# A change to a kernel

A Trainium2 kernel in raw Bass. Each change is traced through the code before it is run; then its result is given, and at the end why.

## The inputs

From the reference program:

~~~python
kernel_name = 'mk_seq_postln_d1_jaxref_r8_36a04b'
_drawn_inputs = setup_inputs
def setup_inputs(seed: int=0):
    np.random.seed(seed)
    _w = jnp.asarray
    def _L0_attn_setup():
        import jax, jax.numpy as jnp
        import numpy as np
        B, S, D_IN = (2, 256, 128)
        D_OUT, H, WINDOW = (128, 16, 64)
        HD = D_OUT // H
        key = jax.random.key(seed)
        k1, k2, k3, k4 = jax.random.split(key, 4)
        scale_in = 1.0 / np.sqrt(D_IN)
        scale_out = 1.0 / np.sqrt(D_OUT)
        return {'x': jax.random.normal(k1, (B, S, D_IN), dtype=jnp.float32), 'w_qkv': jax.random.normal(k2, (3 * D_OUT, D_IN), dtype=jnp.float32) * scale_in, 'w_out': jax.random.normal(k3, (D_OUT, D_OUT), dtype=jnp.float32) * scale_out, 'b_out': jax.random.normal(k4, (D_OUT,), dtype=jnp.float32) * scale_out}
    _L0_attn_in = _L0_attn_setup()
    def _L0_ffn_setup():
        import jax, jax.numpy as jnp
        import numpy as np
        B, S, H = (2, 128, 128)
        DFF = 256
        E = 8
        TOPK = 2
        def _expert_ffn(x, w1, b1, w2, b2, wg, bg, w3, b3):
            x1 = jnp.einsum('bsh,hf->bsf', x, w1) + b1
            x2 = jnp.einsum('bsh,hf->bsf', x, w2) + b2
            z = x1 * x2
            s = jax.nn.silu(jnp.einsum('bsf,fg->bsg', z, wg) + bg)
            return jnp.einsum('bsg,gh->bsh', s, w3) + b3
        key = jax.random.key(seed)
        ks = jax.random.split(key, 12)
        sc = 0.02
        return {'x': jax.random.normal(ks[0], (B, S, H), jnp.float32), 'gate_w': jax.random.normal(ks[1], (H, E), jnp.float32) * sc, 'gate_b': jnp.zeros((E,), jnp.float32), 'w1': jax.random.normal(ks[2], (E, H, DFF), jnp.float32) * sc, 'b1': jnp.zeros((E, DFF), jnp.float32), 'w2': jax.random.normal(ks[3], (E, H, DFF), jnp.float32) * sc, 'b2': jnp.zeros((E, DFF), jnp.float32), 'wg': jax.random.normal(ks[4], (E, DFF, DFF), jnp.float32) * sc, 'bg': jnp.zeros((E, DFF), jnp.float32), 'w3': jax.random.normal(ks[5], (E, DFF, H), jnp.float32) * sc, 'b3': jnp.zeros((E, H), jnp.float32)}
    _L0_ffn_in = _L0_ffn_setup()
    _d = {'L0_attn_x': _L0_attn_in['x'], 'L0_attn_w_qkv': _L0_attn_in['w_qkv'], 'L0_attn_w_out': _L0_attn_in['w_out'], 'L0_attn_b_out': _L0_attn_in['b_out'], 'L0_ffn_gate_w': _L0_ffn_in['gate_w'], 'L0_ffn_gate_b': _L0_ffn_in['gate_b'], 'L0_ffn_w1': _L0_ffn_in['w1'], 'L0_ffn_b1': _L0_ffn_in['b1'], 'L0_ffn_w2': _L0_ffn_in['w2'], 'L0_ffn_b2': _L0_ffn_in['b2'], 'L0_ffn_wg': _L0_ffn_in['wg'], 'L0_ffn_bg': _L0_ffn_in['bg'], 'L0_ffn_w3': _L0_ffn_in['w3'], 'L0_ffn_b3': _L0_ffn_in['b3']}
    _x0 = _d['L0_attn_x']
    _d['L0_attn_x'] = jax.random.normal(jax.random.fold_in(jax.random.key(seed), 1), (4, 512, 128), dtype=_x0.dtype)
    del _x0
    return _d
def setup_inputs(seed=0):
    import zlib
    import numpy as np
    out = dict(_drawn_inputs(seed))
    spreads = {'L0_ffn_gate_b': (0.0, 0.1),
     'L0_ffn_b1': (0.0, 0.8),
     'L0_ffn_b2': (0.0, 0.8),
     'L0_ffn_bg': (0.0, 0.7),
     'L0_ffn_b3': (0.0, 0.8)}
    factors = {'L0_ffn_w1': 8.0, 'L0_ffn_w2': 8.0, 'L0_ffn_wg': 8.0, 'L0_ffn_w3': 4.668}
    for name, (base, spread) in spreads.items():
        noise = np.random.default_rng([zlib.crc32(name.encode()), seed]).standard_normal(out[name].shape)
        drawn = base * np.exp(spread * noise) if base else spread * noise
        out[name] = jnp.asarray(drawn.astype(out[name].dtype))
    for name, factor in factors.items():
        out[name] = (out[name] * factor).astype(out[name].dtype)
    return out
~~~

## The kernel

This version passes the check below. Parts that the changes do not touch are left out, as marked.

~~~python
from contextlib import ExitStack
import concourse.bass as bass
from concourse import mybir
F32 = mybir.dt.float32
F32R = mybir.dt.float32r
BF16 = mybir.dt.bfloat16
I32 = mybir.dt.int32
U32 = mybir.dt.uint32
ALU = mybir.AluOpType
ACT = mybir.ActivationFunctionType
AX_X = mybir.AxisListType.X
P = 128
HEADS = 16
HD = 8
WINDOW = 64
QT = 64
UNIT = 256
HALO = WINDOW
KEYS = UNIT + HALO
WIN = UNIT // QT
MASKED = -1.0e30
EPS = 1e-5
ROW = P + 2
def count(t, per, add):
    g, c = t
    return g * (4 * per) + (c * per + add)
def wait(eng, sem, value):
    if not (isinstance(value, int) and value <= 0):
        eng.wait_ge(sem, value)
def rounds(t, per):
    g, c = t
    return g * per + (c // 4 + 1) * per
def tile_count(n, per, add):
    g, c = n
    return g * (8 * per) + (c * per + add)
def tile_rounds(n, per):
    g, c = n
    return g * per + (c // 8 + 1) * per
# ... lines 39 to 45 left out
def later(t, d):
    return (t[0], t[1] + d)
def is_step(t, step):
    return isinstance(t[0], int) and t[1] == step
def moe_layer_program(nc, x, w_qkv, w_out, b_out, gate_w, gate_b, w1, b1, w2, b2, wg, bg, w3, b3, out):
    B, S, D = x.shape
    E, _, F = w1.shape
    TOKENS = B * S
    STEPS = TOKENS // P
    PER_BATCH = S // P
    UNITS = TOKENS // UNIT
    SCALE = float(HD) ** -0.5
    assert D == P and HEADS * HD == D and PER_BATCH == 4 and E == 8 == STEPS - 8 and F == 2 * P
    ASSIGNED = 2 * TOKENS
    TILES = ASSIGNED // P + E - 1
    REGION = TOKENS + P
    SPARE = E * REGION
    EARLY = STEPS - 4
    FULL = (2 * EARLY * P - E * (P - 1) + P - 1) // P
    REST = TILES - FULL
    NOWHERE = 1 << 20
    x_rows = x.rearrange("b s d -> (b s) d")
    out_tokens = out.rearrange("b s d -> (b s) d").rearrange("(p t) d -> p t d", p=P)
    q_scratch = nc.dram_tensor("q_scratch", (2, 2, P, UNIT), F32, kind="Internal").ap()
    k_scratch = nc.dram_tensor("k_scratch", (2, 2, P, KEYS), F32, kind="Internal").ap()
    routed = nc.dram_tensor("routed", (SPARE + P, ROW), F32, kind="Internal").ap()
    expert_out = nc.dram_tensor("expert_out", (ASSIGNED, D), F32, kind="Internal").ap()
    two_tokens = expert_out.rearrange("(p t k) d -> p t k d", p=P, k=2)
    with ExitStack() as ctx:
        def sb(name, shape, dt=F32):
            return ctx.enter_context(nc.sbuf_tensor(name, shape, dt))
        def sem(name):
            return ctx.enter_context(nc.semaphore(name))
        bank = [ctx.enter_context(nc.psum_tensor(f"bank{i}", [P, 512], F32)) for i in range(8)]
# ... lines 80 to 138 left out
        before = [sb(f"before{i}", [P, E], BF16) for i in range(2)]
# ... lines 140 to 286 left out
        FIRST = -3
# ... lines 288 to 295 left out
        def has(s, lo, hi):
            return s is None or lo <= s <= hi
# ... lines 298 to 317 left out
        def of_expert(w, e):
            part = w[:, bass.ds(e, 1)]
            return part.rearrange("p o a n -> p (o a n)") if len(part.shape) == 4 else part.rearrange("p o n -> p (o n)")
        def unit_at(t, d):
            g, c = t
            assert (c + d) % 2 == 0
            return g, (c + d) // 2
        def ucount(u, per, add):
            g, c = u
            return g * (2 * per) + (c * per + add)
        def pcount(u, per):
            g, c = u
            return g * per + (c // 2 + 1) * per
        POOL_PARTS = 2
        EARLY_LINKS, LATE_LINKS = 18, 14
# ... lines 333 to 337 left out
        def load_two(eng, q):
            eng.dma_start(y_two[:, 4 * q:4 * q + 4, :, :], two_tokens[:, 4 * q:4 * q + 4, :, :]).then_inc(two_loaded[q], 16)
        def store_keys(eng, i):
            return eng.dma_start(k_scratch[i].rearrange("w f n -> f w n"), k_parts[:, :, :].bitcast(F32))
# ... lines 342 to 345 left out
        def _(eng):
# ... lines 347 to 362 left out
            def slot(t, s):
                if t[1] % 2 == 0 and has(s, 0, STEPS - 6):
                    load_unit(unit_at(t, 4))
                if t[1] % 2 and has(s, -3, STEPS - 5):
                    u = unit_at(t, 3)
                    i = u[1] % 2
                    wait_apart(eng, wait_value, const_ready, stacked[i], pcount(later(u, -2), 192))
                    wait(eng, q_hi, ucount(u, 1, 1))
                    wait(eng, q_lo, ucount(u, 1, 1))
                    eng.dma_start(q_scratch[i].rearrange("w f n -> f w n"),
                                  q_parts[:, :, :].bitcast(F32)).then_inc(q_out, 16)
                if t[1] % 2 == 0 and has(s, -2, STEPS - 4):
                    u = unit_at(t, 2)
                    i = u[1] % 2
                    if s != -2:
                        wait(eng, k_hi, ucount(u, 1, 1))
                        wait(eng, k_lo, ucount(u, 1, 1))
                        store_keys(eng, i).then_inc(k_out, 16)
                    if s is None or s >= 2:
                        wait_apart(eng, wait_value, const_ready, t_filled, count(t, 4, 0))
                    else:
                        eng.wait_ge(zeros_ready[i], 1)
                    eng.wait_ge(q_out, ucount(u, 16, 16))
                    for part in range(8):
                        if s != -2 or part < 8 - POOL_PARTS:
                            stack_queries(eng, i, part).then_inc(stacked[i], 16)
                    if s != -2:
                        eng.wait_ge(k_out, ucount(u, 16, 16))
                        for part in range(4):
                            stack_keys(eng, i, part).then_inc(stacked[i], 16)
                if s == 3:
                    eng.wait_ge(const_ready, 1)
                    eng.dma_start(routed[SPARE:SPARE + P, :], pad[:, :]).then_inc(spare_written, 16)
                if s is None:
                    e = t[0] * 4 + (t[1] - 4)
                    for c, w in enumerate((w1, w2)):
                        eng.dma_start(w_up[:, bass.ds(e, 1), c, :],
                                      w[bass.ds(e, 1)].rearrange("e h f -> h e f")).then_inc(experts_loaded, 16)
                    for held, w in ((w_gate, wg), (w_down, w3)):
                        eng.dma_start(held[:, bass.ds(e, 1), :, :].rearrange("p e c n -> p (e c) n"),
                                      w[bass.ds(e, 1)].rearrange("e (c p) n -> p (e c) n", p=P)).then_inc(experts_loaded, 16)
                if has(s, 4, STEPS - 1):
                    v = later(t, -4)
                    wait_apart(eng, wait_value, const_ready, scattered[v[1] % 4], rounds(v, 32))
                    eng.nop().then_inc(rows_free[v[1] % 4], 1)
                if s is not None and STEPS - 4 <= s < STEPS:
                    held, b = ((b_up[:, :, 0, :], b1), (b_up[:, :, 1, :], b2), (b_gate[:, :, :], bg),
                               (b_down[:, :, :], b3))[s - STEPS + 4]
                    eng.dma_start(held, b.unsqueeze(0).broadcast_to([P, *b.shape])).then_inc(experts_loaded, 16)
            run_slots(eng, slot)
            eng.wait_ge(early_chain, EARLY_LINKS)
            for i in range(4):
                eng.wait_ge(scattered[i], 32 * EARLY // 4)
            def pad_ends():
                eng.wait_ge(pad_chain, 2)
# ... lines 418 to 553 left out
            def slot(t, s):
                if has(s, 4, STEPS):
                    scatter(later(t, -4))
                if s == -1:
                    eng.memset(q_stack[1][:, :, :, :].bitcast(F32), 0.0).then_inc(zeros_ready[1], 1)
                if s == 1:
                    eng.wait_ge(loaded, 16 * 4)
                    eng.tensor_tensor(x_all[:, :, :], x_all[:, :, :], bo[:, :].unsqueeze(1).to_broadcast([P, STEPS, P]),
                                      ALU.add).then_inc(xb_ready, 1)
                if t[1] % 2 == 0 and has(s, -2, STEPS - 4):
                    key_slots(unit_at(t, 2))
                if has(s, 3, STEPS + 2):
                    gap_of_two(later(t, -3))
                if s == -2:
                    eng.wait_ge(q_out, 16)
                    eng.wait_ge(zeros_ready[0], 1)
                    for part in range(8 - POOL_PARTS, 8):
                        stack_queries(eng, 0, part).then_inc(first_stacked, 16)
                    eng.wait_ge(first_stacked, 16 * POOL_PARTS)
                    eng.nop().then_inc(stacked[0], 16 * POOL_PARTS)
                if has(s, 2, STEPS + 1):
                    normalise(later(t, -2))
                if has(s, 3, STEPS + 2):
                    weights_of_two(later(t, -3))
# ... lines 578 to 624 left out
        def _(eng):
            eng.wait_ge(weights_T, 1)
            for c in range(2):
                eng.copy(wT[:, c, :].rearrange("p (d h g) -> p g h d", d=HD, h=4),
                         unit_bank[:, P * c:P * c + P].rearrange("p (g h d) -> p g h d", g=4, h=4)).then_inc(weights_ready, 1)
            eng.copy(wT[:, 2, :], unit_bank[:, 2 * P:3 * P]).then_inc(weights_ready, 1)
            eng.copy(woT[:, :], out_bank[:, 0:P]).then_inc(weights_ready, 1)
            eng.wait_ge(halo_ready, 1)
            eng.wait_ge(dve_const, 3)
            def tokens_T(u):
                i = u[1] % 2
                wait(eng, xT_made, ucount(u, 1, 1))
                wait(eng, k_made, ucount(u, 1, -1))
                wait(eng, v_made, ucount(u, 1, -1))
                wait(eng, xT_ready, ucount(u, 2, 0))
                eng.copy(xT[i][:, 0:HALO], xT[1 - i][:, UNIT:KEYS]).then_inc(xT_ready, 1)
                eng.copy(xT[i][:, HALO:KEYS], unit_bank[:, 0:UNIT]).then_inc(xT_ready, 1)
            def queries(u):
                i = u[1] % 2
                wait(eng, q_made, ucount(u, 1, 1))
                wait(eng, q_out, ucount(u, 16, 0))
                wait(eng, q_lo, ucount(u, 1, 0))
                wait(eng, halves_ready, ucount(u, 2, 0))
                eng.activation(q_parts[:, 0, :], unit_bank[:, 0:UNIT], ACT.Copy, scale=SCALE).then_inc(q_hi, 1)
                wait(eng, q_hi, ucount(u, 1, 1))
                wait(eng, s_filled, ucount(u, 8, -8))
                for half in range(2):
                    eng.activation(q_halves[i][:, :, half, :],
                                   q_parts[:, 0, :].bitcast(F32).rearrange("p (w q) -> p w q", w=WIN),
                                   ACT.Copy, scale=half_col[:, half:half + 1]).then_inc(halves_ready, 1)
            def keys(u):
                wait(eng, k_made, ucount(u, 1, 1))
                wait(eng, k_out, ucount(u, 16, 0))
                wait(eng, k_lo, ucount(u, 1, 0))
                wait(eng, slots_high, ucount(u, 1, 0))
                wait(eng, slots_low, ucount(u, 4, 0))
                eng.copy(k_parts[:, 0, :], unit_bank[:, 0:KEYS]).then_inc(k_hi, 1)
            def key_slots(u):
                i = u[1] % 2
                eng.wait_ge(k_hi, ucount(u, 1, 1))
                wait(eng, s_filled, ucount(u, 8, -8))
                for c in range(4):
                    eng.activation(k_slots[i][:, c, :], k_parts[:, 0, :].bitcast(F32), ACT.Copy,
                                   scale=slot_col[:, c:c + 1]).then_inc(slots_low, 1)
            def values(u):
                i = u[1] % 2
                wait(eng, v_made, ucount(u, 1, 1))
                wait(eng, o_filled, ucount(u, 2, -2))
                eng.copy(v_aug[i][:, :, :, :].rearrange("p w j (s n) -> p (w j) s n", s=3)[:, :, 0:3:2, :],
                         unit_bank[:, :].rearrange("p (w j s n) -> p (w j) s n", w=WIN, j=4, s=2)).then_inc(v_ready, 1)
            def exps(t, a):
                for h in range(2):
                    wait(eng, t_filled, count(t, 4, 2 * a + h + 1))
                    if h == 0:
                        wait(eng, o_filled, count(t, 1, -1))
                    eng.activation(probs[t[1] % 2][a][:, 512 * h:512 * h + 512], t_bank[h][:, :],
                                   ACT.Exp).then_inc(probs_ready, 1)
            def heads_T(t):
                wait(eng, oT_made, count(t, 1, 1))
                wait(eng, y_made, count(t, 1, 0))
                eng.copy(oT[:, :], out_bank[:, 0:P]).then_inc(oT_ready, 1)
            def copy_values(t):
                wait(eng, o_filled, count(t, 1, 1))
                wait(eng, o_turned, count(t, 1, 0))
                eng.copy(o_raw[:, :, :].rearrange("p i (a q) -> p a i q", a=2),
                         o_bank[:, :].rearrange("p (a i q) -> p a i q", a=2, i=4)).then_inc(o_copied, 1)
            def x1_T(t):
                wait(eng, x1T_made, count(t, 1, 1))
                wait(eng, logits_made, count(t, 1, 0))
                eng.copy(x1T[:, :], route_bank[:, 0:P]).then_inc(x1T_ready, 1)
            def gap_of_two(t):
                wait(eng, gap_ready, count(t, 1, 1))
                eng.activation(gap[:, 1:2], gap[:, 0:1], ACT.Exp).then_inc(gap_exp, 1)
            def slot(t, s):
                odd = t[1] % 2 and has(s, -3, STEPS - 5)
                if has(s, 0, STEPS - 1):
                    exps(t, 0)
                if has(s, 3, STEPS + 2):
                    x1_T(later(t, -3))
                if odd:
                    tokens_T(unit_at(t, 3))
                if t[1] % 2 == 0 and has(s, -2, STEPS - 4):
                    keys(unit_at(t, 2))
                if has(s, 2, STEPS + 1):
                    heads_T(later(t, -2))
                if has(s, 0, STEPS - 1):
                    exps(t, 1)
                if s == -2:
                    eng.wait_ge(k_lo, 1)
                    store_keys(eng, 0).then_inc(k_out, 16)
                if t[1] % 2 == 0 and has(s, -2, STEPS - 4):
                    key_slots(unit_at(t, 2))
                if s == -2:
                    eng.wait_ge(k_out, 16)
                    for part in range(4):
                        stack_keys(eng, 0, part).then_inc(stacked[0], 16)
                if t[1] % 2 == 0 and has(s, 0, STEPS - 2):
                    values(unit_at(t, 0))
                if odd:
                    queries(unit_at(t, 3))
                if has(s, 1, STEPS):
                    copy_values(later(t, -1))
                if has(s, 3, STEPS + 2):
                    gap_of_two(later(t, -3))
            run_slots(eng, slot)
            def piece(name):
                if name == "values":
                    x1_T((0, STEPS - 2))
                elif name == "project":
                    heads_T((0, STEPS - 1))
                    gap_of_two((0, STEPS - 2))
                elif name == "x1":
                    x1_T((0, STEPS - 1))
                elif name == "logits":
                    gap_of_two((0, STEPS - 1))
            def tile_slot(n, s):
                if has(s, -1, TILES - 2):
                    m = later(n, 1)
                    wait(eng, tile_xT_made, tile_count(m, 1, 1))
                    wait(eng, up_made, tile_count(m, 1, -1))
                    eng.copy(tile_xT[m[1] % 2][:, :], xt_bank[:, 0:P]).then_inc(tile_xT_ready, 1)
                if has(s, 3, TILES + 2):
                    m = later(n, -3)
                    wait(eng, actT_made, tile_count(m, 1, 1))
                    wait(eng, down_made, tile_count(m, 1, -1))
                    eng.copy(actT[m[1] % 2][:, :, :], at_bank[:, 0:F].rearrange("p (c n) -> p c n", c=2)).then_inc(actT_ready, 1)
                if has(s, 1, TILES):
                    m = later(n, -1)
                    wait(eng, zT_made, tile_count(m, 1, 1))
                    wait(eng, gate_made, tile_count(m, 1, -1))
                    eng.copy(zT[m[1] % 2][:, :, :], zt_bank[:, 0:F].rearrange("p (c n) -> p c n", c=2)).then_inc(zT_ready, 1)
                if has(s, 2, TILES + 1):
                    m = later(n, -2)
                    wait(eng, gate_ready, tile_count(m, 1, 1))
                    wait(eng, actT_made, tile_count(m, 1, -1))
                    eng.activation(act[m[1] % 2][:, :], gate_in[m[1] % 2][:, :], ACT.Silu).then_inc(act_ready, 1)
            run_end(piece, tile_slot)
            eng.wait_ge(all_sent, 1)
            for q in (1, 3):
                load_two(eng, q)
            for q in range(4):
                eng.wait_ge(bias_ready, q + 1)
                for t in range(4 * q, 4 * q + (4 if q < 3 else 2)):
                    eng.activation(out_all[:, t, :], total_all[:, t, :], ACT.Identity, bias=inv_all[:, 3, t:t + 1],
                                   scale=inv_all[:, 2, t:t + 1]).then_inc(out_ready, 1)
        @block.vector
        def _(eng):
            wait_value = eng.alloc_register("wait_value")
            eng.memset(xT[1][:, :], 0.0).then_inc(halo_ready, 1)
            eng.wait_ge(ident_ready, 1)
            eng.tensor_reduce(head_of[:, :], ident[:, :].rearrange("p (d f) -> p f d", d=HD), AX_X,
                              ALU.add).then_inc(dve_const, 1)
            eng.wait_ge(dve_const, 1)
            eng.tensor_reduce(half_col[:, :], head_of[:, :].rearrange("p (h s l) -> p s h l", h=4, s=2),
                              mybir.AxisListType.XY, ALU.add).then_inc(dve_const, 1)
            eng.tensor_reduce(slot_col[:, :].rearrange("p (l h) -> p l h", l=2),
                              head_of[:, :].rearrange("p (h s l) -> p l h s", h=4, s=2), AX_X,
                              ALU.add).then_inc(dve_const, 1)
            eng.memset(q_stack[0][:, :, :, :].bitcast(F32), 0.0).then_inc(zeros_ready[0], 1)
            def beside_maxima():
                eng.wait_ge(masks_ready, 1)
                for half in range(2):
                    r, o = slice(64 * half, 64 * half + 64), slice(64 - 64 * half, 128 - 64 * half)
                    eng.memset(shift_w[r, half, :, :].bitcast(F32), -1.0).then_inc(shift_const, 1)
                    eng.tensor_copy(shift_w[o, half, :, :], mask_f[o, :, :]).then_inc(shift_const, 1)
                    for a in range(2):
                        eng.tensor_copy(shift[a][half][o, :, :],
                                        delta[o, :].unsqueeze(1).to_broadcast([64, 8, QT])).then_inc(shift_const, 1)
                for i in range(2):
                    eng.memset(v_aug[i][:, :, :, 2 * HD:4 * HD], 1.0).then_inc(shift_const, 1)
            def find_top(t, a, h):
                if h == 0:
                    wait(eng, shift_ready, count(t, 4, 2 * a - 2))
                wait(eng, s_filled, count(t, 4, 2 * a + h + 1))
                eng.tensor_reduce(top[a][:, 4 * h:4 * h + 4],
                                  s_bank[h][:, :].rearrange("p (s k) -> p s k", s=4), AX_X,
                                  ALU.max).then_inc(s_read, 1)
            def spread_top(t, a, half):
                if half == 0:
                    wait(eng, t_filled, count(t, 4, 2 * a + 2 - 4))
                    eng.wait_ge(s_read, count(t, 4, 2 * a + 2))
                r = slice(64 * half, 64 * half + 64)
                eng.tensor_tensor(shift[a][half][r, :, :], top[a][r, :].unsqueeze(2).to_broadcast([64, 8, QT]),
                                  delta[r, :].unsqueeze(1).to_broadcast([64, 8, QT]),
                                  ALU.mult).then_inc(shift_ready, 1)
# ... lines 810 to 812 left out
            def denominators(t):
                wait(eng, o_turned, count(t, 1, 1))
                wait(eng, o_ready, count(t, 1, 0))
                eng.reciprocal(o_den[:, :, :], of_turned(3 * HD, P - HD)).then_inc(den_ready, 1)
            def divide(t):
                wait(eng, oT_made, count(t, 1, 0))
                eng.wait_ge(den_ready, count(t, 1, 1))
                eng.tensor_tensor(o_norm[:, :, :, :], of_turned(0, P + HD, [1, HD]),
                                  o_den[:, :, :].unsqueeze(3).to_broadcast([P, 4, 4, HD]), ALU.mult).then_inc(o_ready, 1)
            def residual(t):
                g, c = t
                if is_step(t, 0):
                    eng.wait_ge(xb_ready, 1)
                wait(eng, y_made, count(t, 1, 1))
                wait(eng, x1_ready, count(t, 2, 0))
                wait(eng, res_chain, count(t, 3, 0))
                xs = x_all[:, c, :] if isinstance(g, int) else x_all[:, bass.ds(g * 4 + c, 1), :].rearrange("p o d -> p (o d)")
                eng.tensor_tensor(res[:, :], out_bank[:, P:2 * P], xs, ALU.add).then_inc(res_chain, 1)
            def statistics(t):
                eng.wait_ge(res_chain, count(t, 3, 1))
                eng.bn_stats(stats[:, :], res[:, :]).then_inc(res_chain, 1)
            def mean_variance(t):
                wait_apart(eng, wait_value, const_ready, res_chain, count(t, 3, 2))
                eng.bn_aggr(mean_var[:, :], stats[:, :]).then_inc(res_chain, 1)
# ... lines 837 to 841 left out
            def split_keys(u):
                wait(eng, k_hi, ucount(u, 1, 1))
                eng.tensor_tensor(k_parts[:, 1, :], unit_bank[:, 0:KEYS], k_parts[:, 0, :].bitcast(F32),
                                  ALU.subtract).then_inc(k_lo, 1)
            def biased_logits(t):
                if is_step(t, 0):
                    eng.wait_ge(loaded, 16 * 4)
                    eng.wait_ge(const_ready, 1)
                wait(eng, logits_made, count(t, 1, 1))
                wait(eng, gap_ready, count(t, 1, 0))
                eng.tensor_tensor(logits[:, :], route_bank[:, P:P + E], gate_bias[:, :], ALU.add).then_inc(route_chain, 1)
            def best_logits(t):
                wait_apart(eng, wait_value, const_ready, route_chain, count(t, 5, 1))
                eng.max(best[:, :], logits[:, :]).then_inc(route_chain, 1)
            def best_experts(t):
                wait_apart(eng, wait_value, const_ready, route_chain, count(t, 5, 2))
                eng.max_index(best_at[:, :], best[:, :], logits[:, :]).then_inc(route_chain, 1)
            def mark_chosen(t):
                eng.wait_ge(route_chain, count(t, 5, 3))
                wait(eng, place_chain, count(t, 4, 0))
                eng.tensor_tensor(chosen[:, :, :], expert_iota[:, :].unsqueeze(1).to_broadcast([P, 2, E]),
                                  best_at[:, 0:2].unsqueeze(2).to_broadcast([P, 2, E]),
                                  ALU.is_equal).then_inc(route_chain, 1)
            def mark_picked(t):
                eng.wait_ge(route_chain, count(t, 5, 4))
                wait(eng, rank_made, count(t, 1, 0))
                wait(eng, before_ready, count(t, 1, 0))
                eng.tensor_tensor(picked[:, :], chosen[:, 0, :], chosen[:, 1, :], ALU.add).then_inc(route_chain, 1)
            def places_of_experts(t):
                i = t[1] % 2
                wait(eng, rank_made, count(t, 1, 1))
                eng.tensor_tensor(place_e[:, :], route_bank[:, P + E:P + 2 * E], expert_base[:, :], ALU.add).then_inc(place_chain, 1)
                eng.wait_ge(route_chain, count(t, 5, 5))
                eng.tensor_tensor(before[1 - i][:, :], before[i][:, :], picked[:, :], ALU.add).then_inc(before_ready, 1)
            def places_of_chosen(t):
                eng.wait_ge(place_chain, count(t, 4, 1))
                eng.tensor_tensor(place_2[:, :, :], chosen[:, :, :], place_e[:, :].unsqueeze(1).to_broadcast([P, 2, E]),
                                  ALU.mult).then_inc(place_chain, 1)
            def sum_places(t):
                eng.wait_ge(place_chain, count(t, 4, 2))
                eng.tensor_reduce(place_f[:, :], place_2[:, :, :], AX_X, ALU.add).then_inc(place_chain, 1)
            def whole_places(t):
                eng.wait_ge(place_chain, count(t, 4, 3))
                wait(eng, rows_free[t[1] % 4], rounds(t, 1))
                eng.tensor_copy(place[t[1] % 4][:, :], place_f[:, :]).then_inc(place_chain, 1)
            links = [0]
            def link(ins, chain):
                links[0] += 1
                ins.then_inc(chain, 1)
                eng.wait_ge(chain, links[0])
            def ends_of(counts, chain):
                link(eng.tensor_tensor(ends_2[:, :, :], upto[:, :, :], counts[:, :].unsqueeze(1).to_broadcast([1, E, E]), ALU.mult), chain)
                link(eng.tensor_reduce(ends[:, :], ends_2[:, :, :], AX_X, ALU.add), chain)
            def tiles_of(first, n, row0, chain):
                link(eng.tensor_tensor(passed[:, 0:n, :], ends[:, :].unsqueeze(1).to_broadcast([1, n, E]),
                                       tile_at[:, 0:n].unsqueeze(2).to_broadcast([1, n, E]), ALU.is_le), chain)
                link(eng.tensor_reduce(table_f[:, 0, 0:n], passed[:, 0:n, :], AX_X, ALU.add), chain)
                link(eng.tensor_tensor(jumps[:, 0:n, :], passed[:, 0:n, :], jump[:, :].unsqueeze(1).to_broadcast([1, n, E]), ALU.mult), chain)
                link(eng.tensor_reduce(table_f[:, 1, 0:n], jumps[:, 0:n, :], AX_X, ALU.add), chain)
                link(eng.tensor_tensor(table_f[:, 1, 0:n], table_f[:, 1, 0:n], row0, ALU.add), chain)
                link(eng.tensor_scalar(tile_expert[:, 4 + first:4 + first + n], table_f[:, 0, 0:n], float(E - 1), None, ALU.min), chain)
                link(eng.tensor_scalar(tile_row[:, first:first + n], table_f[:, 1, 0:n], float(SPARE), None, ALU.min), chain)
            def early_total():
                eng.wait_ge(totals_made, 1)
                link(eng.tensor_copy(total[:, :], route_bank[0:1, 2 * P:2 * P + E]), early_chain)
            def early_table():
                link(eng.tensor_tensor(need_16[:, :, :], total[:, :].unsqueeze(2).to_broadcast([1, E, 16]),
                                       full_steps[:, :].unsqueeze(1).to_broadcast([1, E, 16]), ALU.is_ge), early_chain)
                link(eng.tensor_reduce(need[:, :], need_16[:, :, :], AX_X, ALU.add), early_chain)
                ends_of(need, early_chain)
                link(eng.tensor_scalar(jump[:, :], need[:, :], -float(P), float(REGION), ALU.mult, ALU.add), early_chain)
                tiles_of(0, FULL, tile_row0[:, 0:FULL], early_chain)
                link(eng.tensor_scalar(taken_upto[:, 1:E + 1], ends[:, :], float(FULL), None, ALU.min), early_chain)
                link(eng.tensor_tensor(taken[:, 0:E], taken_upto[:, 1:E + 1], taken_upto[:, 0:E], ALU.subtract), early_chain)
                link(eng.tensor_tensor(taken_step[:, :], taken[:, 1:E + 1], taken[:, 0:E], ALU.subtract), early_chain)
                link(eng.tensor_scalar(taken_step[:, :], taken_step[:, :], float(P), float(REGION), ALU.mult, ALU.add), early_chain)
                link(eng.tensor_scalar(rest_row0[:, :], tile_at[:, 0:REST], taken[0:1, 0:1], float(P), ALU.add, ALU.mult), early_chain)
                assert links[0] == EARLY_LINKS
            def rest_needed():
                links[0] = 0
                eng.wait_ge(totals_made, 2)
                link(eng.tensor_copy(total[:, :], route_bank[0:1, P:P + E]), table_chain)
                eng.tensor_tensor(pad_f[:, :], total[:, :], expert_base[0:1, :], ALU.add).then_inc(pad_chain, 1)
                eng.wait_ge(pad_chain, 1)
                eng.tensor_copy(pad_row[:, :], pad_f[:, :]).then_inc(pad_chain, 1)
                link(eng.tensor_tensor(need_16[:, :, :], total[:, :].unsqueeze(2).to_broadcast([1, E, 16]),
                                       steps16[:, :].unsqueeze(1).to_broadcast([1, E, 16]), ALU.is_gt), table_chain)
                link(eng.tensor_reduce(need[:, :], need_16[:, :, :], AX_X, ALU.add), table_chain)
                link(eng.tensor_tensor(need[:, :], need[:, :], taken[:, 0:E], ALU.subtract), table_chain)
                ends_of(need, table_chain)
            def rest_table():
                link(eng.scalar_tensor_tensor(out=jump[:, :], in0=need[:, :], scalar=-float(P), in1=taken_step[:, :],
                                              op0=ALU.mult, op1=ALU.add), table_chain)
                tiles_of(FULL, REST, rest_row0[:, :], table_chain)
                assert links[0] == LATE_LINKS
            def slot(t, s):
                if s == EARLY + 3:
                    early_total()
                top_t, res_t, route_t = later(t, 1), later(t, -2), later(t, -3)
                find = has(s, -1, STEPS - 2)
                adds, routes = has(s, 2, STEPS + 1), has(s, 3, STEPS + 2)
                if find:
                    find_top(top_t, 0, 0)
                    find_top(top_t, 0, 1)
                if adds:
                    denominators(res_t)
                    divide(res_t)
                if find:
                    spread_top(top_t, 0, 0)
                    spread_top(top_t, 0, 1)
                if t[1] % 2 == 0 and has(s, -2, STEPS - 4):
                    split_keys(unit_at(t, 2))
                if s == -2:
                    beside_maxima()
                if routes:
                    biased_logits(route_t)
                    best_logits(route_t)
                if find:
                    find_top(top_t, 1, 0)
                if routes:
                    best_experts(route_t)
                if find:
                    find_top(top_t, 1, 1)
                if adds:
                    residual(res_t)
                if routes:
                    mark_chosen(route_t)
                if adds:
                    statistics(res_t)
                if routes:
                    mark_picked(route_t)
                if adds:
                    mean_variance(res_t)
                if find:
                    spread_top(top_t, 1, 0)
                    spread_top(top_t, 1, 1)
                if t[1] % 2 and has(s, -3, STEPS - 5):
                    split_queries(unit_at(t, 3))
                if routes:
                    places_of_experts(route_t)
                    places_of_chosen(route_t)
                if routes:
                    sum_places(route_t)
                if routes:
                    whole_places(route_t)
                if s == EARLY + 3:
                    early_table()
            run_slots(eng, slot)
            def route(t):
                biased_logits(t)
                best_logits(t)
                best_experts(t)
                mark_chosen(t)
                mark_picked(t)
            def places(t):
                places_of_experts(t)
                places_of_chosen(t)
                sum_places(t)
                whole_places(t)
            def piece(name):
                if name == "values":
                    denominators((0, STEPS - 1))
                    divide((0, STEPS - 1))
                elif name == "project":
                    route((0, STEPS - 2))
                elif name == "ranks":
                    residual((0, STEPS - 1))
                    statistics((0, STEPS - 1))
                    mean_variance((0, STEPS - 1))
                    places((0, STEPS - 2))
                elif name == "logits":
                    route((0, STEPS - 1))
                elif name == "places":
                    places((0, STEPS - 1))
                elif name == "totals":
                    rest_needed()
                elif name == "table":
                    rest_table()
            def tile_slot(n, s):
                e = experts_at(mybir.EngineType.DVE, n, s, (2, 0))
                if has(s, 4, TILES + 3):
                    m = later(n, -4)
                    wait(eng, down_made, tile_count(m, 1, 1))
                    wait(eng, base_ready, tile_count(m, 1, 1))
                    wait(eng, y_ready, tile_count(m, 1, 0))
                    eng.tensor_tensor(y_in[:, :], down_bank[:, 0:P], base[m[1] % 2][:, :], ALU.add).then_inc(down_read, 1)
                if 2 in e:
                    m = later(n, -2)
                    wait(eng, gate_made, tile_count(m, 1, 1))
                    wait(eng, act_ready, tile_count(m, 1, -1))
                    eng.tensor_tensor(gate_in[m[1] % 2][:, :], gate_bank[:, 0:F], of_expert(b_gate, e[2]),
                                      ALU.add).then_inc(gate_ready, 1)
                if has(s, 4, TILES + 3):
                    m = later(n, -4)
                    eng.wait_ge(down_read, tile_count(m, 1, 1))
                    eng.tensor_scalar(y[m[1] % 8][:, :], y_in[:, :], tile_x[m[1] % 8][:, P + 1:ROW], None,
                                      ALU.mult).then_inc(y_ready, 1)
                if 0 in e:
                    wait(eng, up_made, tile_count(n, 1, 1))
                    wait(eng, z_ready, tile_count(n, 1, 0))
                    eng.tensor_tensor(up[:, :, :].rearrange("p a n -> p (a n)"), up_bank[:, :], of_expert(b_up, e[0]),
                                      ALU.add).then_inc(up_ready, 1)
                    eng.wait_ge(up_ready, tile_count(n, 1, 1))
                    wait(eng, zT_made, tile_count(n, 1, -1))
                    eng.tensor_tensor(z[n[1] % 2][:, :], up[:, 0, :], up[:, 1, :], ALU.mult).then_inc(z_ready, 1)
            eng.wait_ge(experts_loaded, 16 * (4 * E + 4))
            run_end(piece, tile_slot)
            def shift_of_mean(q):
                t = slice(4 * q, 4 * q + 4)
                eng.wait_ge(inv_ready, q + 1)
                eng.scalar_tensor_tensor(out=inv_all[:, 3, t], in0=mean_all[:, t, 0], scalar=-1.0, in1=inv_all[:, 2, t],
# ... lines 1053 to 1072 left out
        def _(eng):
# ... lines 1074 to 1080 left out
            def tokens_T(u):
                g, c = u
                i = c % 2
                eng.wait_ge(x_loaded[i], pcount(u, 16))
                wait(eng, v_ready, ucount(u, 1, -1))
                wait(eng, k_lo, ucount(u, 1, 0))
                wait(eng, k_hi, ucount(u, 1, 0))
                for j in range(2):
                    ins = eng.transpose(unit_bank[:, P * j:P * j + P], x_unit[i][:, j, :], ident[:, :])
                ins.then_inc(xT_made, 1)
# ... lines 1091 to 1094 left out
            def keys(u):
                i = u[1] % 2
                wait(eng, q_hi, ucount(u, 1, 1))
                wait(eng, q_lo, ucount(u, 1, 1))
                eng.matmul(unit_bank[:, 0:KEYS], wT[:, 1, :], xT[i][:, :]).then_inc(k_made, 1)
# ... lines 1100 to 1106 left out
            def max_scores(t, a):
                i, w = (t[1] // 2) % 2, 2 * (t[1] % 2) + a
                first = int(t[1] % PER_BATCH == 0 and a == 0)
                u = (t[0], t[1] // 2)
                wait(eng, halves_ready, ucount(u, 2, 2))
                if is_step(t, 0):
                    eng.wait_ge(masks_ready, 1)
                for h in range(2):
                    if h == 0:
                        wait(eng, slots_low, ucount(u, 4, 4))
                    else:
                        wait(eng, slots_high, ucount(u, 1, 1))
                    wait(eng, s_read, count(t, 4, 2 * a + h - 1))
                    eng.matmul(s_bank[h][:, :], ident_b[:, :], mask_q[:, first:first + 1, :].to_broadcast([P, 4, P]),
                               start=True, stop=False)
                    eng.matmul(s_bank[h][:, :], q_halves[i][:, w, :, :],
                               k_slots[i][:, 4 * h:4 * h + 4, QT * w:QT * w + P],
                               start=False, stop=True).then_inc(s_filled, 1)
            def shifted_scores(t, a):
                i, w = (t[1] // 2) % 2, 2 * (t[1] % 2) + a
                first = int(t[1] % PER_BATCH == 0 and a == 0)
                u = (t[0], t[1] // 2)
                if is_step(t, 0):
                    eng.wait_ge(shift_const, 10)
                wait(eng, shift_ready, count(t, 4, 2 * a + 2))
                wait(eng, stacked[i], pcount(u, 192))
                for h in range(2):
                    wait(eng, probs_ready, count(t, 4, 2 * a + h - 1))
                    for l in range(2):
                        grp = 2 * h + l
                        eng.matmul(t_bank[h][:, 256 * l:256 * l + 256], k_stack[i][:, grp, QT * w:QT * w + P],
                                   q_stack[i][:, grp, :, QT * w:QT * w + QT], start=(l == 0), stop=False,
                                   skip_group_check=True)
                    eng.matmul(t_bank[h][:, :], shift_w[:, h, first, :], shift[a][h][:, :, :], start=False,
                               stop=True, skip_group_check=True).then_inc(t_filled, 1)
            def weighted_values(t, a):
                i, w = (t[1] // 2) % 2, 2 * (t[1] % 2) + a
                if a == 0:
                    wait(eng, v_ready, ucount((t[0], t[1] // 2), 1, 1))
                    wait(eng, o_copied, count(t, 1, 0))
                wait(eng, probs_ready, count(t, 4, 2 * a + 2))
                for pair in range(2):
                    for j in range(4):
                        c = (4 * j + 2 * pair) * QT
                        o = 256 * a + P * pair
                        ins = eng.matmul(o_bank[32 * j:32 * j + 32, o:o + P], v_aug[i][:, w, j, 2 * HD * pair:2 * HD * pair + 32],
                                         probs[t[1] % 2][a][:, c:c + P])
                if a == 1:
                    ins.then_inc(o_filled, 1)
            def turn_values(t):
                wait(eng, o_copied, count(t, 1, 1))
                wait_apart(eng, wait_value, const_ready, res_chain, count(t, 3, -2))
                for head in range(4):
                    ins = eng.transpose(out_bank[:, P * head:P * head + P], o_raw[:, head, :], ident[:, :])
                ins.then_inc(o_turned, 1)
            def heads_T(t):
                wait(eng, o_ready, count(t, 1, 1))
                eng.transpose(out_bank[:, 0:P], o_norm[:, :, :, :].rearrange("p j i d -> p (j i d)"),
                              ident[:, :]).then_inc(oT_made, 1)
            def project_out(t):
                wait(eng, oT_ready, count(t, 1, 1))
                eng.matmul(out_bank[:, P:2 * P], oT[:, :], woT[:, :]).then_inc(y_made, 1)
            def early_totals():
                eng.wait_ge(before_ready, EARLY)
                eng.wait_ge(place_chain, 4 * EARLY - 3)
                eng.matmul(route_bank[:, 2 * P:2 * P + E], ones_b[:, :], before[EARLY % 2][:, :]).then_inc(totals_made, 1)
            def x1_T(t):
                if is_step(t, EARLY):
                    early_totals()
                    eng.wait_ge(early_chain, 1)
                wait(eng, x1_ready, count(t, 2, 1))
                wait(eng, place_chain, count(t, 4, -3))
                eng.transpose(route_bank[:, 0:P], rows[t[1] % 4][:, 0, 0:P], ident[:, :]).then_inc(x1T_made, 1)
            def gate_logits(t):
                if is_step(t, 0):
                    eng.wait_ge(loaded, 16 * 4)
                    eng.wait_ge(const_ready, 1)
                wait(eng, x1T_ready, count(t, 1, 1))
                eng.matmul(route_bank[:, P:P + E], x1T[:, :], gate[:, :]).then_inc(logits_made, 1)
            def ranks(t):
                i = t[1] % 2
                wait(eng, route_chain, count(t, 5, 5))
                wait(eng, before_ready, count(t, 1, 0))
                eng.matmul(route_bank[:, P + E:P + 2 * E], below[:, :], picked[:, :], start=True, stop=False)
                eng.matmul(route_bank[:, P + E:P + 2 * E], ones_b[:, :], before[i][:, :], start=False, stop=True).then_inc(rank_made, 1)
            def slot(t, s):
                odd = t[1] % 2 and has(s, -3, STEPS - 5)
                if has(s, -1, STEPS - 2):
                    max_scores(later(t, 1), 0)
                if has(s, 2, STEPS + 1):
                    turn_values(later(t, -2))
                if has(s, 0, STEPS - 1):
                    shifted_scores(t, 0)
                if has(s, 3, STEPS + 2):
                    x1_T(later(t, -3))
                if odd:
                    tokens_T(unit_at(t, 3))
                if t[1] % 2 == 0 and has(s, -2, STEPS - 4):
                    keys(unit_at(t, 2))
                if has(s, 1, STEPS):
                    weighted_values(later(t, -1), 0)
                if has(s, 2, STEPS + 1):
                    heads_T(later(t, -2))
                if has(s, 3, STEPS + 2):
                    gate_logits(later(t, -3))
                if has(s, -1, STEPS - 2):
                    max_scores(later(t, 1), 1)
                if has(s, 2, STEPS + 1):
                    project_out(later(t, -2))
                if has(s, 0, STEPS - 1):
                    shifted_scores(t, 1)
                if t[1] % 2 == 0 and has(s, 0, STEPS - 2):
                    values(unit_at(t, 0), s == STEPS - 2)
                if odd:
                    queries(unit_at(t, 3))
                if has(s, 1, STEPS):
                    weighted_values(later(t, -1), 1)
                if has(s, 3, STEPS + 2):
                    ranks(later(t, -3))
            run_slots(eng, slot)
            def totals():
                eng.wait_ge(place_chain, 4 * STEPS)
                eng.wait_ge(before_ready, STEPS)
                eng.matmul(route_bank[:, P:P + E], ones_b[:, :], before[STEPS % 2][:, :]).then_inc(totals_made, 1)
            def piece(name):
                if name == "values":
                    turn_values((0, STEPS - 1))
                    x1_T((0, STEPS - 2))
                elif name == "project":
                    heads_T((0, STEPS - 1))
                    gate_logits((0, STEPS - 2))
                elif name == "ranks":
                    project_out((0, STEPS - 1))
                    ranks((0, STEPS - 2))
                elif name == "x1":
                    x1_T((0, STEPS - 1))
                elif name == "logits":
                    gate_logits((0, STEPS - 1))
                elif name == "places":
                    ranks((0, STEPS - 1))
                elif name == "totals":
                    totals()
            eng.wait_ge(s_read, 4 * STEPS)
            eng.wait_ge(probs_ready, 4 * STEPS)
            eng.wait_ge(v_ready, UNITS)
            eng.wait_ge(early_chain, EARLY_LINKS)
            eng.wait_ge(experts_loaded, 16 * (4 * E + 4))
            def tile_slot(n, s):
                if s == FULL:
                    eng.wait_ge(table_chain, LATE_LINKS)
                e = experts_at(mybir.EngineType.PE, n, s)
                if 4 in e:
                    m = later(n, -4)
                    wait(eng, actT_ready, tile_count(m, 1, 1))
                    wait(eng, down_read, tile_count(m, 1, 0))
                    for c in range(2):
                        ins = eng.matmul(down_bank[:, 0:P], actT[m[1] % 2][:, c, :],
                                         w_down[:, bass.ds(e[4], 1), c, :].rearrange("p o n -> p (o n)"),
                                         start=(c == 0), stop=(c == 1))
                    ins.then_inc(down_made, 1)
                if 2 in e:
                    m = later(n, -2)
                    wait(eng, zT_ready, tile_count(m, 1, 1))
                    wait(eng, gate_ready, tile_count(m, 1, 0))
                    for c in range(2):
                        ins = eng.matmul(gate_bank[:, 0:F], zT[m[1] % 2][:, c, :],
                                         w_gate[:, bass.ds(e[2], 1), c, :].rearrange("p o n -> p (o n)"),
                                         start=(c == 0), stop=(c == 1))
                    ins.then_inc(gate_made, 1)
                if has(s, -1, TILES - 2):
                    m = later(n, 1)
                    wait(eng, tile_loaded[m[1] % 8], tile_rounds(m, 16))
                    wait(eng, tile_xT_ready, tile_count(m, 1, 0))
                    eng.transpose(xt_bank[:, 0:P], tile_x[m[1] % 8][:, 0:P], ident[:, :]).then_inc(tile_xT_made, 1)
                if has(s, 3, TILES + 2):
                    m = later(n, -3)
                    wait(eng, act_ready, tile_count(m, 1, 1))
                    wait(eng, actT_ready, tile_count(m, 1, 0))
                    if s == 3:
                        eng.wait_ge(o_copied, STEPS)
                    for c in range(2):
                        ins = eng.transpose(at_bank[:, P * c:P * c + P], act[m[1] % 2][:, P * c:P * c + P], ident[:, :])
                    ins.then_inc(actT_made, 1)
                if has(s, 1, TILES):
                    m = later(n, -1)
                    wait(eng, z_ready, tile_count(m, 1, 1))
                    wait(eng, zT_ready, tile_count(m, 1, 0))
# ... lines 1294 to 1301 left out
_INS = ["L0_attn_x", "L0_attn_w_qkv", "L0_attn_w_out", "L0_attn_b_out", "L0_ffn_gate_w", "L0_ffn_gate_b",
        "L0_ffn_w1", "L0_ffn_b1", "L0_ffn_w2", "L0_ffn_b2", "L0_ffn_wg", "L0_ffn_bg", "L0_ffn_w3", "L0_ffn_b3"]
_OUTS = [((4, 512, 128), "float32")]
def kernel(**inputs):
# ... lines 1306 to 1311 left out
    for name in _INS:
        a = _np.ascontiguousarray(inputs[name])
        arrays[f"in_{name}_dram"] = a
        args.append(nc.dram_tensor(f"in_{name}_dram", a.shape, _mybir.dt.from_np(a.dtype), kind="ExternalInput").ap())
    for i, (shape, dtype) in enumerate(_OUTS):
        dt = _mybir.dt.from_np(_np.dtype(dtype))
        args.append(nc.dram_tensor(f"out_{i}_dram", shape, dt, kind="ExternalOutput").ap())
# ... lines 1319 to 1322 left out
~~~

## The check

Each version is built for the chip and then run in the instruction-level simulator with its race detector on. The run must end, and the outputs must be finite and agree with the reference within bounds. A version can fail by a data race, a semaphore race, a deadlock, NaN or inf, wrong values, a read of memory that it has not written, or a refusal by the build. The simulator fills memory that was never written with NaN and refuses most reads of bytes that still belong to an earlier tile. The race detector takes semaphore waits and drains, with what follows from them, as order. Queue order serves between TensorE's matmuls and transposes, except in the row-tile case below; on another engine it does not order a compute instruction's write after an earlier compute instruction's read, whatever the distance. It also counts as data races, when nothing orders them, two engines on one PSUM bank and 32-partition quadrant, reads included; two matmuls from different row tiles of one tiling mode into one bank and quadrant; and two Pool instructions in which different Q7 cores both read or both write the same 16 partitions, the cores being counted from each operand's start partition. A wait on an engine's compute instruction covers its earlier compute instructions. Most reads of SBUF or PSUM bytes last written under another tensor's name are refused, padding included.

## Change 1, to the kernel above

~~~diff
--- before.py
+++ after.py
@@ -699,14 +699,14 @@
                 odd = t[1] % 2 and has(s, -3, STEPS - 5)
                 if has(s, 0, STEPS - 1):
                     exps(t, 0)
-                if has(s, 3, STEPS + 2):
-                    x1_T(later(t, -3))
                 if odd:
                     tokens_T(unit_at(t, 3))
                 if t[1] % 2 == 0 and has(s, -2, STEPS - 4):
                     keys(unit_at(t, 2))
                 if has(s, 2, STEPS + 1):
                     heads_T(later(t, -2))
+                if has(s, 3, STEPS + 2):
+                    x1_T(later(t, -3))
                 if has(s, 0, STEPS - 1):
                     exps(t, 1)
                 if s == -2:
@@ -953,25 +953,23 @@
                     split_keys(unit_at(t, 2))
                 if s == -2:
                     beside_maxima()
-                if routes:
-                    biased_logits(route_t)
-                    best_logits(route_t)
                 if find:
                     find_top(top_t, 1, 0)
-                if routes:
-                    best_experts(route_t)
-                if find:
                     find_top(top_t, 1, 1)
                 if adds:
                     residual(res_t)
                 if routes:
-                    mark_chosen(route_t)
+                    biased_logits(route_t)
                 if adds:
                     statistics(res_t)
                 if routes:
-                    mark_picked(route_t)
+                    best_logits(route_t)
                 if adds:
                     mean_variance(res_t)
+                if routes:
+                    best_experts(route_t)
+                    mark_chosen(route_t)
+                    mark_picked(route_t)
                 if find:
                     spread_top(top_t, 1, 0)
                     spread_top(top_t, 1, 1)
@@ -1197,8 +1195,6 @@
                     turn_values(later(t, -2))
                 if has(s, 0, STEPS - 1):
                     shifted_scores(t, 0)
-                if has(s, 3, STEPS + 2):
-                    x1_T(later(t, -3))
                 if odd:
                     tokens_T(unit_at(t, 3))
                 if t[1] % 2 == 0 and has(s, -2, STEPS - 4):
@@ -1208,11 +1204,13 @@
                 if has(s, 2, STEPS + 1):
                     heads_T(later(t, -2))
                 if has(s, 3, STEPS + 2):
-                    gate_logits(later(t, -3))
+                    x1_T(later(t, -3))
                 if has(s, -1, STEPS - 2):
                     max_scores(later(t, 1), 1)
                 if has(s, 2, STEPS + 1):
                     project_out(later(t, -2))
+                if has(s, 3, STEPS + 2):
+                    gate_logits(later(t, -3))
                 if has(s, 0, STEPS - 1):
                     shifted_scores(t, 1)
                 if t[1] % 2 == 0 and has(s, 0, STEPS - 2):
~~~

### Trace

1. Hunks, in order.
   - ACT `slot`: `x1_T(later(t, -3))` moves from after `exps(t, 0)` to after `heads_T(later(t, -2))`. It reads `route_bank`, writes `x1T`, waits x1T_made and logits_made, and raises x1T_ready.
   - DVE `slot`: `biased_logits` moves behind `residual`, `best_logits` behind `statistics`, and the other three behind `mean_variance`. Touched, among others: `route_bank`, `logits`, `best`, `best_at`, `chosen`, `picked`; semaphores route_chain and res_chain.
   - PE `slot`, first part: `x1_T` leaves its place before `tokens_T`.
   - PE `slot`, second part: `x1_T` takes the place of `gate_logits` after `heads_T`, and `gate_logits` goes after `project_out`. Bank: `route_bank`; semaphores x1T_made, logits_made, totals_made.

2. Sizes: TOKENS = 4·512 = 2048, STEPS = 16, EARLY = 12. Slots with `s is None` cover the expert loads, `e = t[0] * 4 + (t[1] - 4)`. The body of `run_slots` is left out.

3. ACT order, middle slot s = 6. `heads_T(4)` waits oT_made 5. PE issues that transpose before `x1_T(3)`, so the new ACT order matches the new PE order. `tokens_T` and `keys` on ACT wait xT_made and k_made, whose PE producers printed here also precede PE `heads_T`. PE's next dependent, `gate_logits(3)`, waits x1T_ready 4, which ACT raises after `heads_T`. No cycle in this pair.

4. DVE chain, s = 6. `residual(4)` waits y_made 5, and PE `project_out(4)` precedes `gate_logits(3)`, so `biased_logits(3)` on logits_made 4 can follow. Does `find_top(7,1,h)` starve? It waits s_filled 31 and 32 from `max_scores(later(t, 1), 1)`, which PE issues after `x1_T(3)`. That transpose waits x1_ready and `place_chain, count(t, 4, -3)` = 9, raised in DVE's slot 5. This proceeds.

5. Data order in the routing chain. Each link still waits on its predecessor's count: `best_logits` on 5c+1, `best_experts` on 5c+2, `mark_chosen` on 5c+3, `mark_picked` on 5c+4. `wait_apart` is left out, but its arguments are unchanged. Interleaved `statistics` uses `res` and `stats`, not `logits` or `best`.

6. `route_bank` between engines. PE `x1_T` still waits place_chain 4c−3, the previous step's DVE read of the rank columns. `gate_logits` still waits x1T_ready, the end of the ACT copy. `biased_logits` waits logits_made, and `ranks` waits `route_chain, count(t, 5, 5)`. The accesses remain chained by semaphores.

7. `out_bank`: `heads_T` and `project_out` keep their relative order and waits, so moving `x1_T` between them opens no access there.

8. First routing slot, s = 3: `x1_T(0)` has place_chain target −3, which `wait` skips, and x1_ready 1. `heads_T(1)` before it needs o_ready 2 from DVE `divide(1)` in the same slot. DVE's earlier calls there are `find_top(4,0,*)`, fed by PE `max_scores(4,0)` at the head of the slot, and `denominators(1)`, fed by PE `turn_values(1)`, which also stands before `heads_T(1)`. This clears.

9. Does the special step 12 survive? PE `x1_T` begins `if is_step(t, EARLY): early_totals()`, and only there is totals_made raised for the first time. `later(t, -3)` is step 12 at slot s = 15. DVE `slot` opens with `if s == EARLY + 3: early_total()`, whose first line is `eng.wait_ge(totals_made, 1)`: again slot 15, ahead of everything else DVE does there.

10. What does PE now need before `early_totals` in slot 15? `max_scores` is off (limit 14). Next are `turn_values(13)`, `shifted_scores(15, 0)`, `weighted_values(14, 0)`, then `heads_T(13)`, then `x1_T(12)`. `heads_T(13)` has `wait(eng, o_ready, count(t, 1, 1))` = 13+1 = 14. The printed o_ready increment is in `divide`, one per step; slots 2 to 14 give steps 0 to 12, hence 13. The fourteenth is `divide(13)`, called under `if adds: divide(res_t)` in DVE slot 15, after `early_total`.

11. So PE holds at o_ready ≥ 14 before raising totals_made, while DVE holds at totals_made ≥ 1 before raising o_ready to 14. Before the change `x1_T(12)` stood ahead of `heads_T(13)`, behind only `turn_values(13)` and `shifted_scores(15, 0)`, whose shift_ready count 62 comes from DVE slot 14. Could slot 15 lie outside `run_slots`? Its follow-up pieces start with `x1_T((0, STEPS - 2))` and `turn_values((0, STEPS - 1))`, so slots through 16 are inside. The only other totals_made increment, `totals()`, comes later on PE.

12. Weighing: steps 3 to 8 leave no unordered access in what is printed, and the cycle in slot 15 is met on every schedule, since both engines issue their waits in program order. The forecast is a deadlock between PE and DVE at slot 15.

Verdict before the run: it deadlocks (chance of passing: 3 in 100).

### Result

The version deadlocked.

~~~text
DeadlockException: Deadlock detected!
simulate(): machine quiescent with 8 timeline(s) still parked — deadlock:
  Core 0: DVE waits for PE, PE waits for DVE.
  The program has branches, so an instruction said to be still to come may never run.
  Core 0: DVE is stuck at I-4402 (TensorCopy, kernel.py:906): totals_made (Sem110) is 0 and must be >= 1. PE I-7006 (Matmult, kernel.py:1170) would add 1, but comes 2 instructions after I-7003, where PE is stuck; 1 more instruction would add to it.
  Core 0: PE is stuck at I-7003 (Matmult, kernel.py:1162): o_ready (Sem194) is 13 and must be >= 14. DVE I-4409 (TensorTensor, kernel.py:820) would add 1, but comes 4 instructions after I-4402, where DVE is stuck; 2 more instructions would add to it.
  Core 0: ACT is stuck at I-3089 (EventSemaphore, just before kernel.py:685): oT_made (Sem195) is 13 and must be >= 14. PE I-7003 (Matmult, kernel.py:1162) would add 1, but PE is stuck at it; 2 more instructions would add to it.
  Core 0: PL is stuck at I-1645 (EventSemaphore, just before kernel.py:535): route_chain (Sem205) is 60 and must be >= 63. DVE I-4416 (TensorTensor, kernel.py:852) would add 1, but comes 8 instructions after I-4402, where DVE is stuck; 19 more instructions would add to it.
  Core 0: SP is stuck at I-412 (EventSemaphore, just before kernel.py:308): early_chain (Sem111) is 0 and must be >= 18. DVE I-4402 (TensorCopy, kernel.py:906) would add 1, but DVE is stuck at it; 17 more instructions would add to it.
~~~

## Trying a fix

Steps 9 to 11 found this fault: PE I-7003 is `heads_T(13)`, waiting with o_ready 13 of 14; DVE I-4402 is `early_total`, waiting with totals_made 0 of 1. The ACT, PL and SP waits follow. The repair tried here raises totals_made before `heads_T(13)`.

~~~diff
--- before.py
+++ after.py
@@ -1171,5 +1171,4 @@
             def x1_T(t):
                 if is_step(t, EARLY):
-                    early_totals()
                     eng.wait_ge(early_chain, 1)
                 wait(eng, x1_ready, count(t, 2, 1))
@@ -1196,4 +1195,6 @@
                 if has(s, 0, STEPS - 1):
                     shifted_scores(t, 0)
+                if s == EARLY + 3:
+                    early_totals()
                 if odd:
                     tokens_T(unit_at(t, 3))
~~~

In slot 15 `early_totals` needs before_ready 12 and place_chain 45, both raised in DVE slot 14, so DVE can pass `early_total` and reach `divide(13)`. The moved `x1_T(12)` still waits for early_chain 1 before it rewrites `route_bank`, and place_chain 45 covers the earlier DVE read. The counts stay the same. The risk left is a second cycle or race in the moved routing calls, hidden until now; the printed waits show none. Chance of passing: 92 in 100.

The patched version passed the check.

The pass confirms that slot 15 completes without a deadlock or a detected race; the patched version was not run on a chip. The patch cures the fault: `early_totals` returns to its old point in PE's slot and adds no wait. The routing moves all stay; only the matmul of the totals does not follow `x1_T`. Neither hunk was tested alone. The later pieces call `x1_T` for steps 14 and 15 only, so no other place needs mending.

## Why change 1 failed

The rule comes from the code and the message: no queue passes its waiting instruction, so an increment must not stand behind a wait that needs the other engine to pass its own wait for that increment. Before the change, PE issued `x1_T(12)`, with `early_totals()` inside it, ahead of `heads_T(13)`. The Trainium skill's debugging-hangs page lists unsatisfiable semaphore waits as a hang cause, and its TensorE page keeps MATMULs in program order, so a chip would hang too (not run).

The trace in hindsight. The forecast was right, and steps 9 to 11 decided it; they hold when recounted. Step 11's shift_ready 62 for `shifted_scores(15, 0)` also recounts, as 4·15 + 2. Step 11 inferred the extent of `run_slots`, whose body is left out, from the pieces that follow it; the stuck instructions settle that slot 15 is reached. Step 5 rests partly on the unseen `wait_apart`. The routing order of steps 3 to 8 stays in the patched version, whose pass settles those doubts for the simulator.

To carry over. When a call is moved later in one engine's slot, list every semaphore that it raises, one raised only in a special-step branch included. For each step at which it is raised, check whether another engine waits for it before raising, directly or through a third engine, what the calls now placed ahead need.
